# A change to a kernel

A Trainium2 kernel in raw Bass. Each change is traced through the code before it is run; then its result is given, and at the end why.

## The inputs

The reference program's inputs, by name, type and shape:

~~~text
x: float32 [8, 1024, 512]
cond_1024: float32 [8, 512]
L0_cond_base_layer: float32 [512, 512]
L0_cond_w1: float32 [512, 512]
L0_cond_b1: float32 [512]
L0_cond_w2: float32 [512, 8192]
L0_cond_b2: float32 [8192]
L0_cond_ln_g: float32 [512]
L0_cond_ln_b: float32 [512]
L1_cond_weight: float32 [512, 512]
~~~

## The kernel

This version passes the check below. Parts that the changes do not touch are left out, as marked.

~~~python
from contextlib import ExitStack
import concourse.bass as bass
from concourse import mybir
ALU = mybir.AluOpType
ACT = mybir.ActivationFunctionType
F32 = mybir.dt.float32
F32R = mybir.dt.float32r
P = 128
B = 8
T = 1024
D = 512
RANK = 8
KC = D // P
HALVES = 2
TH = T // HALVES
UNITS = 16
STORED = 5
BANKS = 4
RTMP = 2
LN_EPS = 1e-5
D_EPS = 1e-8
YS_SCALE = float(D) ** -0.5
STREAMS = 7
PAIRS = 4
RAW = 6
X_RING = 4
Q_RING = 8
FAST = (1, 3, 4, 5, 6, 7)
STEPS = (("a11", "b11", 0, True), ("a12", "b21", 2, True), ("s2", "t2", 0, False), ("s3", "t3", 2, True),
         ("s1", "t1", 0, False), ("s4", "b22", 0, False), ("a22", "t4", 2, False))
X_QUARTER = {"b11": (0, 0), "b21": (0, 1), "b12": (1, 0), "b22": (1, 1)}
X_LAST = {(0, 0): "t1", (0, 1): "t4", (1, 0): "t3", (1, 1): "b22", "sum": "t2"}
X_HOME = {"b11": (0, 0), "b21": (0, 1), "b22": (1, 1), "t1": (0, 0), "t3": (1, 0), "t4": (0, 1), "t2": "sum"}
X_LOADS = (((1, 0), (0, 0), (0, 1), (1, 1)), ((0, 0), (0, 1), (1, 0), (1, 1)))
Q_HOME = {"a11": (0, 0), "a12": (0, 1), "a22": (1, 1), "s2": (0, 0), "s3": (1, 0), "s4": (0, 1), "s1": "sum"}
ORDER = (1, 3, 0, 5, 6, 7)
NO = {b: i for i, b in enumerate(ORDER)}
FIRST = 3
PAIR = (2, 4)
PAIR_SLOT = {"b11": 0, "b21": 1, "t2": 2, "t3": 3, "t1": 4, "b22": 0, "t4": 1}
PAIR_T = ("b11", "b21", "t2", "t1", "t3", "b22", "t4")
PAIR_S = ("s1", "s3", "s2", "s4")
LATE_AT = {(3, 4): (5, 0), (3, 5): (5, 1), (3, 6): (5, 2), (4, 0): (5, 3), (4, 4): (6, 0), (4, 5): (6, 1),
           (4, 6): (6, 2), (5, 0): (6, 3), (5, 5): (7, 0), (5, 6): (7, 1), (6, 0): (7, 2), (6, 1): (7, 3)}
W2_AFTER = {(1, 2): 7, ("pair", 1): 5, ("pair", 4): 4}
W2_HOME = (0, 1, 2, 3, 4, 5, 6, 0, 1, 2, 3, 4, 0, 1, 2, 3)
def cond_residual_kernel(nc, xT, condp, w0T, w0n, w1n, wm, w2u, b2q, out):
    ctx = ExitStack()
    with ctx:
        def sb(name, shape, dt=F32):
            return ctx.enter_context(nc.sbuf_tensor(name, shape, dt))
        def sem(name):
            return ctx.enter_context(nc.semaphore(name))
        base = sb("base", [P, STORED, KC, D])
        w0s = sb("w0s", [P, 2, KC, D], F32R)
        qs = sb("qs", [P, Q_RING, 2, D], F32R)
# ... lines 57 to 84 left out
        d_row = nc.dram_tensor("d_row", (P, KC), F32).ap()
# ... lines 86 to 94 left out
        def pair_t(x):
            at = PAIR_SLOT[x]
            return xs[:, at] if at < X_RING else qs[:, 6:8]
        def w0_quarter(i, j):
            return w0raw[:, 2 * j:2 * j + 2, 2 * P * i:2 * P * i + 2 * P]
        s_raw = {"s1": s1_raw, "s3": w0_quarter(1, 0), "s2": w0_quarter(0, 0), "s4": w0_quarter(0, 1)}
        def w1_part(i, j, k):
            return w1s[:, 2 * i + k, 2 * P * j:2 * P * j + 2 * P]
        def pair_block(o, j):
            return base[:, PAIR[0] - 1:PAIR[1]:PAIR[1] - PAIR[0], o, 2 * P * j:2 * P * j + 2 * P]
# ... lines 105 to 108 left out
        tiles = [ctx.enter_context(nc.psum_tensor(f"tile{i}", [P, D], F32)) for i in range(BANKS)]
        acc2 = ctx.enter_context(nc.psum_tensor("acc2", [P, D], F32))
        spare = ctx.enter_context(nc.psum_tensor("spare", [P, D], F32))
        aux = [ctx.enter_context(nc.psum_tensor(f"aux{i}", [P, D], F32)) for i in range(2)]
# ... lines 113 to 179 left out
        t3_added = sem("t3_added")
# ... lines 181 to 195 left out
        EARLY = FIRST * KC
# ... lines 197 to 241 left out
        def x_raw(b, home):
            return raw[raw_at[b, home]]
        def raw_loaded(engine, b, home):
            engine.wait_ge(x_loaded[raw_at[b, home]], 16 * raw_loads[b, home])
        def x_slot(b, x):
            return xs[:, x_op[b, x] % X_RING]
        def q_slot(b, q):
            return qs[:, q_op[b, q] % Q_RING]
        def q_raw(b, home):
            if home == "sum":
                return q_sum[:]
            i, j = home
            return base[:, (b - 1) % STORED, 2 * j:2 * j + 2, 2 * P * i:2 * P * i + 2 * P]
        def late_fast(b):
            return KC * len([f for f in FAST if STORED <= f <= b])
        def keep(b, cc):
            return (b - 1) * KC + cc + 1
        def rs_free(engine, b, kc):
            if b == 0:
                return
            if b > FIRST:
                engine.wait_ge(r_used, 3 * b)
            elif kc < KC - 1:
                engine.wait_ge(r_used, 3 * (b - 1) + kc + 1)
            else:
                engine.wait_ge(tile_done, b * KC)
        block = ctx.enter_context(nc.Block())
        @block.sync
        def _(sp):
            def load_w2(unit):
                at = W2_HOME[unit]
                if at in W2_HOME[:unit]:
                    sp.wait_ge(acc2_steps, max(u for u in range(unit) if W2_HOME[u] == at) + 1)
                elif at == 5:
                    sp.wait_ge(h_turned, 1)
                elif at == 6:
                    sp.wait_ge(h_done, 1)
                sp.dma_start(streams[at], w2u[unit]).then_inc(w2_loaded[at], 16)
            def load_x(b, h, cp):
                at = raw_at[b, (h, cp)]
                if raw_after[b, (h, cp)]:
                    sp.wait_ge(x_lo, raw_after[b, (h, cp)])
                else:
                    sp.wait_ge(acc2_steps, UNITS)
                sp.dma_start(raw[at], xT[b, h, cp]).then_inc(x_loaded[at], 16)
# ... lines 287 to 298 left out
            sp.dma_start(b2s, b2q).then_inc(b2_loaded, 16)
            sp.wait_ge(t_lo, len(PAIR_T))
            sp.dma_start(w0nat, w0n).then_inc(w0n_loaded, 16)
            def store_block(b, name, slot):
                h, oh = int(name[2]) - 1, int(name[1]) - 1
                sp.wait_ge(block_out, dve_no[b, name, 1])
                sp.dma_start(out[b, h, oh], pairs[:, slot]).then_inc(stored[slot], 16)
# ... lines 306 to 330 left out
        def _(pool):
# ... lines 332 to 343 left out
            for c in range(2):
                for g in range(2):
                    for q in range(2):
                        src = ident[:, q * 64:(q + 1) * 64].rearrange("p (r b) -> p r b", b=B)[:, :, 4 * g:4 * g + 4]
                        dst = perm[:, 2 * c + g].rearrange("p (u v r b) -> p u v r b", u=2, v=2, b=4)
                        for i in range(2):
                            at = dst[:, q, i] if c else dst[:, i, q]
                            nc.gpsimd.tensor_copy(at, src).then_inc(perm_ready, 1)
            def add_t3(b):
                raw_loaded(pool, b, (1, 0))
                nc.gpsimd.dma_start(x_raw(b, (1, 0)), xT[b, 1, 1], accum_op=ALU.add).then_inc(t3_added, 16)
            def add_t1(b):
                pool.wait_ge(x_lo, x_op[b, "b11"] + 1)
                pool.wait_ge(x_stepped, 2 * FAST.index(b) + 1)
                nc.gpsimd.dma_start(x_raw(b, (0, 0)), xT[b, 1, 0], accum_op=ALU.add).then_inc(t1_added, 16)
            def masked(b):
                if b < 4:
                    pool.wait_ge(squared, 1)
                else:
                    pool.wait_ge(squared, 2)
                if b == 2:
                    pool.wait_ge(tile_done, EARLY)
                elif b > 2:
                    pool.wait_ge(ac_done, keep(b - 2, KC - 1))
                nc.gpsimd.tensor_scalar(amk[:, b % 2], asq[:, b // 4].bitcast(F32), mask[:, 0, b % 4:b % 4 + 1], None,
                                        ALU.mult).then_inc(amk_ready, 1)
            pool.wait_ge(mask_ready, 1)
            masked(0)
            masked(1)
            masked(2)
            add_t3(1)
            masked(3)
            add_t1(1)
            masked(4)
            add_t3(3)
            masked(5)
            add_t1(3)
            masked(6)
            add_t3(4)
            add_t1(4)
            add_t3(5)
            masked(7)
            add_t1(5)
            add_t3(6)
            add_t1(6)
            add_t3(7)
            add_t1(7)
        @block.scalar
        def _(act):
            nc.scalar.dma_start(w0raw[:, 0], w0T[:, 0]).then_inc(w0_loaded[0], 16)
            act.wait_ge(pool_step, 1)
            nc.scalar.activation(lns[:, 15, 0:1], ones[:, 0:1], ACT.Sqrt)
            def w0_high(kc):
                act.wait_ge(w0_eyed, kc + 1)
                nc.scalar.copy(w0s[:, 0, kc], w0raw[:, kc]).then_inc(w0_hi, 1)
            def r_high(b, kc):
                act.wait_ge(r_eyed, b * KC + kc + 1)
                rs_free(act, b, kc)
                nc.scalar.copy(rs[:, kc, 0], rtmp[:, kc % RTMP]).then_inc(r_hi, 1)
            def evacuate_base(b, chunks=range(KC)):
                for cc in chunks:
                    act.wait_ge(tile_done, b * KC + cc + 1)
                    nc.scalar.copy(base[:, ORDER[b] - 1, cc, :], tiles[cc][:]).then_inc(bank_free, 1)
            def w1_square(kc):
                act.wait_ge(w1_loaded[kc], 16)
                nc.scalar.activation(w1sq[:, kc], w1s[:, kc], ACT.Square).then_inc(w1sq_ready, 1)
            w0_high(0)
            r_high(0, 0)
            w1_square(0)
            act.wait_ge(ln_step, 5)
            nc.scalar.activation(lns[:, 12, 0:B], lns[:, 2, 0:B], ACT.Sqrt).then_inc(ln_root, 1)
            w1_square(1)
            w0_high(1)
            r_high(0, 1)
            w1_square(2)
            w1_square(3)
            w0_high(2)
            r_high(0, 2)
            w0_high(3)
            r_high(0, 3)
            act.wait_ge(d2_done, 1)
            nc.scalar.copy(d2_rows, aux[1][:, 0:P]).then_inc(d2_copied, 1)
# ... lines 426 to 431 left out
            nc.scalar.dma_start(d_row, dinv[:, ORDER[0]]).then_inc(d_gathered, 16)
            r_high(1, 0)
            r_high(1, 1)
            evacuate_base(0, (0, 1))
            act.wait_ge(z_ready, 1)
# ... lines 437 to 444 left out
            def pair_scale(x, i, j):
                for k in range(2):
                    for g, batch in enumerate(PAIR):
                        nc.scalar.activation(pair_raw[x][:, k, 2 * P * g:2 * P * g + 2 * P], w1_part(i, j, k), ACT.Copy,
                                             scale=ys[:, batch, 2 * i + k:2 * i + k + 1]).then_inc(t_scaled, 1)
            def t_high(x):
                nc.scalar.copy(pair_t(x)[:, 0], pair_raw[x]).then_inc(t_hi, 1)
            def pair_evacuate(name, j, oh, h):
                for m in range(2):
                    act.wait_ge(pair_done, 2 * j + m + 1)
                    nc.scalar.copy(pair_block(2 * oh + m, h),
                                   tiles[m][:].rearrange("p (g n) -> p g n", g=2)).then_inc(pair_copied, 1)
# ... lines 457 to 486 left out
            pair_evacuate("c", 4, 1, 1)
            def x_high(b, x):
                home = X_HOME[x] if b in FAST else x
                if b in FAST and x in ("t2", "t4"):
                    act.wait_ge(x_stepped, 2 * FAST.index(b) + (1 if x == "t2" else 2))
                elif b in FAST and x[0] == "t":
                    act.wait_ge(t3_added if x == "t3" else t1_added, 16 * (FAST.index(b) + 1))
                else:
                    raw_loaded(act, b, home)
                if x_op[b, x] >= X_RING:
                    act.wait_ge(tile_done, x_used[x_op[b, x] - X_RING])
                nc.scalar.copy(x_slot(b, x)[:, 0], x_raw(b, home)).then_inc(x_hi, 1)
            def squared_rows(to, g, bank, n):
                act.wait_ge(perm_done, n)
                nc.scalar.copy(to[:, g], bank[:]).then_inc(squared, 1)
            def q_high(b, q):
                if b == 0:
                    act.wait_ge(tile_done, EARLY - KC + q + 1)
                    src = tiles[q][:]
                elif b in FAST:
                    if Q_HOME[q] == "sum" or q[0] == "s":
                        act.wait_ge(q_stepped, 4 * FAST.index(b) + {"s1": 1, "s3": 2, "s2": 3, "s4": 4}[q])
                    elif b < STORED:
                        act.wait_ge(p_summed, keep(b, KC - 1))
                    else:
                        act.wait_ge(late_kept, late_fast(b) - (2 if q == "a11" else 0))
                    src = q_raw(b, Q_HOME[q])
                else:
                    act.wait_ge(p_summed, keep(b, q))
                    src = base[:, b - 1, q, :]
                if q_op[b, q] >= Q_RING:
                    act.wait_ge(tile_done, q_used[q_op[b, q] - Q_RING])
                to = q_slot(b, q)[:, 0]
                if b in FAST:
                    to = to.rearrange("p (k n) -> p k n", k=2)
                nc.scalar.copy(to, src).then_inc(p_hi, 1)
            def r_scaled_ahead(b, kc):
                act.wait_ge(r_lo, NO[b] * KC + kc + 1 - RTMP)
                nc.scalar.activation(rtmp[:, kc % RTMP], w1s[:, kc], ACT.Copy,
                                     scale=ys[:, b, kc:kc + 1]).then_inc(r_scaled, 1)
# ... lines 527 to 531 left out
            pair_evacuate("c12", 5, 0, 1)
            r_scaled_ahead(STORED, 0)
            r_scaled_ahead(STORED, 1)
            act.wait_ge(c_done, 1)
            nc.scalar.copy(c_part, aux[1][64:128, :]).then_inc(c_halved, 1)
# ... lines 537 to 541 left out
            squared_rows(csq, 1, aux[0], 4)
            x_high(0, (0, 0))
            x_high(0, (0, 1))
            for cc in range(KC):
                q_high(0, cc)
            def evacuate_out(b, h, o):
                slot = 2 * h + o // 2
                act.wait_ge(tile_done, tile_no[b, h, o])
                if o % 2 == 0 and b > 0:
                    act.wait_ge(stored[slot], 16 * b)
                nc.scalar.activation(pairs[:, slot, o % 2], tiles[o][:], ACT.Copy,
                                     scale=dts[:, b, o:o + 1]).then_inc(bank_free, 1)
                alone = (b, slot) == (B - 1, PAIRS - 1)
                if o % 2 == 1 or alone:
                    part = slice(o % 2, o % 2 + 1) if alone else slice(0, 2)
                    act.wait_ge(bank_free, act_no[b, h, o])
                    nc.scalar.dma_start(out[b, h, o // 2, :, part], pairs[:, slot, part]).then_inc(stored[slot], 16)
            def evacuate_block(b, name, j, slot, oh):
                for m in range(2):
                    act.wait_ge(tile_done, tile_no[b, j, m])
                    if m == 0:
                        act.wait_ge(stored[slot], 16 * b)
                    o = 2 * oh + m
                    by = dts_neg if name in ("c", "c12") else dts
                    nc.scalar.activation(pairs[:, slot, m], tiles[m][:], ACT.Copy,
                                         scale=by[:, b, o:o + 1]).then_inc(bank_free, 1)
            def keep_late(b, j):
                if (b, j) in LATE_AT:
                    n, cc = LATE_AT[b, j]
                    act.wait_ge(ac_done, keep(n, cc))
                    nc.scalar.copy(base[:, (n - 1) % STORED, cc], ranks[cc][:]).then_inc(late_kept, 1)
            def plain_batch(b):
                n = b + 1
                x_high(b, (1, 0))
                if b > 0:
                    r_high(NO[STORED], 0)
                    r_high(NO[STORED], 1)
                evacuate_out(b, 0, 0)
                x_high(b, (1, 1))
                if b > 0:
                    r_scaled_ahead(STORED, 2)
                    r_scaled_ahead(STORED, 3)
                evacuate_out(b, 0, 1)
                if b > 0:
                    r_high(NO[STORED], 2)
                    r_high(NO[STORED], 3)
                evacuate_out(b, 0, 2)
                evacuate_out(b, 0, 3)
                q_high(n, "a11")
                q_high(n, "a12")
                x_high(n, "b11")
                evacuate_out(b, 1, 0)
                x_high(n, "b21")
                evacuate_out(b, 1, 1)
                q_high(n, "s2")
                q_high(n, "s3")
                evacuate_out(b, 1, 2)
                evacuate_out(b, 1, 3)
            def store_last_quarter(b):
                act.wait_ge(bank_free, act_no[b, "c12", 1])
                nc.scalar.dma_start(out[b, 1, 0], pairs[:, 3]).then_inc(stored[3], 16)
            def fast_batch(b):
                n = b + 1
                late = n + 1 if STORED <= n < B - 1 else None
                keep_late(b - 1, 6)
                if b - 1 not in FAST:
                    x_high(b, "t2")
                    q_high(b, "s1")
                evacuate_block(b, "a", 0, 0, 0)
                x_high(b, "t3")
                q_high(b, "s4")
                q_high(b, "a22")
                keep_late(b, 0)
                if late:
                    r_high(NO[late], 0)
                    r_high(NO[late], 1)
                x_high(b, "t1")
                keep_late(b, 1)
                if late:
                    r_scaled_ahead(late, 2)
                    r_scaled_ahead(late, 3)
                if b == B - 2:
                    q_high(n, "a11")
                    q_high(n, "a12")
                x_high(b, "b22")
                evacuate_block(b, "b", 2, 1, 1)
                if late:
                    r_high(NO[late], 2)
                    r_high(NO[late], 3)
                x_high(b, "t4")
                if n not in FAST:
                    if n < B:
                        q_high(n, 0)
                        q_high(n, 1)
                    evacuate_block(b, "c", 4, 2, 1)
                    if n < B:
                        x_high(n, (0, 0))
                        q_high(n, 2)
                        q_high(n, 3)
                        x_high(n, (0, 1))
                    evacuate_block(b, "c12", 5, 3, 0)
                    store_last_quarter(b)
                    return
                if b < B - 2:
                    q_high(n, "a11")
                x_high(n, "b11")
                evacuate_block(b, "c", 4, 2, 1)
                x_high(n, "b21")
                keep_late(b, 4)
                if b < B - 2:
                    q_high(n, "a12")
                evacuate_block(b, "c12", 5, 3, 0)
                store_last_quarter(b)
                x_high(n, "t2")
                q_high(n, "s2")
                q_high(n, "s3")
                q_high(n, "s1")
                keep_late(b, 5)
                if STORED < n + 2 < B:
                    r_scaled_ahead(n + 2, 0)
                    r_scaled_ahead(n + 2, 1)
            for b in range(B):
                if b in FAST:
                    fast_batch(b)
                else:
                    plain_batch(b)
        @block.vector
        def _(dve):
            small = [0]
            def step(instruction):
                small[0] += 1
                instruction.then_inc(ln_step, 1)
                dve.wait_ge(ln_step, small[0])
            turn = [0]
            def d_next(instruction):
                turn[0] += 1
                instruction.then_inc(d_step, 1)
                dve.wait_ge(d_step, turn[0])
            def row(i, n=KC * B):
                return lns[:, i, 0:n]
            def by_chunk(i):
                return lns[:, i].rearrange("p (k b) -> p k b", k=KC)
            def turned(i):
                return aux[0][:, i * P:(i + 1) * P].rearrange("p (k c) -> p k c", k=KC)[:, :, 0:B]
            def over_chunks(i):
                return lns[:, i, 0:B].rearrange("p (k b) -> p k b", k=1).to_broadcast([P, KC, B])
            def over_partitions(i):
                return row(i, B).rearrange("p (b o) -> p b o", o=1)
            dve.wait_ge(cond_loaded, 16)
            step(nc.vector.tensor_reduce(over_partitions(14), cond.rearrange("p k b -> p b k"),
                                         mybir.AxisListType.X, ALU.add))
            nc.vector.tensor_scalar(ys[:].rearrange("p b k -> p k b"), cond, YS_SCALE, None,
                                    ALU.mult).then_inc(ys_ready, 1)
            dve.wait_ge(ys_ready, 1)
# ... lines 696 to 698 left out
            dve.wait_ge(sum_done, 1)
            step(nc.vector.tensor_scalar(row(0, B), aux[0][:, 0:B], 1.0 / D, None, ALU.mult))
            step(nc.vector.tensor_tensor(by_chunk(1), cond, over_chunks(0), ALU.subtract))
            nc.vector.tensor_tensor(row(5), row(1), row(1), ALU.mult).then_inc(ln_step, 1)
# ... lines 703 to 706 left out
            def add_two(kc):
                dve.wait_ge(w0_loaded[kc], 16)
                blk = w0raw[:, kc, kc * P:(kc + 1) * P]
                nc.vector.scalar_tensor_tensor(blk, ident[:], 2.0, blk, ALU.mult, ALU.add).then_inc(w0_eyed, 1)
            def w0_low(kc):
                dve.wait_ge(w0_hi, kc + 1)
                nc.vector.tensor_tensor(w0s[:, 1, kc], w0raw[:, kc], w0s[:, 0, kc].bitcast(F32),
                                        ALU.subtract).then_inc(w0_lo, 1)
            def r_scale(b, kc):
                n = b * KC + kc
                slot = rtmp[:, kc % RTMP]
                if n >= RTMP:
                    dve.wait_ge(r_lo, n + 1 - RTMP)
                scaled = nc.vector.tensor_scalar(slot, w1s[:, kc], ys[:, ORDER[b], kc:kc + 1], None, ALU.mult)
                if b == 0:
                    scaled.then_inc(r_eyed, 1)
                    return
                scaled.then_inc(r_scaled, 1)
                r_eye(b, kc)
            def r_eye(b, kc):
                n = b * KC + kc
                slot = rtmp[:, kc % RTMP]
                dve.wait_ge(r_scaled, n - KC + 1)
                blk = slot[:, kc * P:(kc + 1) * P]
                nc.vector.scalar_tensor_tensor(blk, ident[:], dinv[:, ORDER[b], kc:kc + 1], blk, ALU.mult,
                                               ALU.add).then_inc(r_eyed, 1)
            def r_low(b, kc):
                dve.wait_ge(r_hi, b * KC + kc + 1)
                nc.vector.tensor_tensor(rs[:, kc, 1], rtmp[:, kc % RTMP], rs[:, kc, 0].bitcast(F32),
                                        ALU.subtract).then_inc(r_lo, 1)
            def r_build(b):
                r_scale(b, 0)
                r_scale(b, 1)
                r_low(b, 0)
                r_scale(b, 2)
                r_low(b, 1)
                r_scale(b, 3)
                r_low(b, 2)
                r_low(b, 3)
# ... lines 746 to 805 left out
            nc.vector.tensor_reduce(mask[:, 0], sel3.rearrange("p q b -> p b q"), mybir.AxisListType.X,
                                    ALU.add).then_inc(mask_ready, 1)
            nc.vector.tensor_scalar(dts_neg[:], dts[:], -1.0, None, ALU.mult).then_inc(dts_turned, 1)
            dve.wait_ge(dts_turned, 1)
            def t_low(x):
                dve.wait_ge(t_hi, PAIR_T.index(x) + 1)
                nc.vector.tensor_tensor(pair_t(x)[:, 1], pair_raw[x], pair_t(x)[:, 0].bitcast(F32),
                                        ALU.subtract).then_inc(t_lo, 1)
            def pair_eyes(x, i):
                for k in range(2):
                    for g, batch in enumerate(PAIR):
                        blk = pair_raw[x][:, k, 2 * P * g + P * k:2 * P * g + P * k + P]
                        nc.vector.scalar_tensor_tensor(blk, ident[:], dinv[:, batch, 2 * i + k:2 * i + k + 1], blk,
                                                       ALU.mult, ALU.add).then_inc(t_eyed, 1)
            def pair_less(x, i, j, what):
                for k in range(2):
                    for g, batch in enumerate(PAIR):
                        cols = slice(2 * P * g, 2 * P * g + 2 * P)
                        nc.vector.scalar_tensor_tensor(pair_raw[x][:, k, cols], w1_part(i, j, k),
                                                       ys[:, batch, 2 * i + k:2 * i + k + 1], pair_raw[what][:, k, cols],
                                                       ALU.mult, ALU.subtract).then_inc(t_stepped, 1)
            def pair_add(name, j, copied, oh, h):
                for m in range(2):
                    dve.wait_ge(pair_done, 2 * j + m + 1)
                    dve.wait_ge(pair_copied, copied + m + 1)
                    to = pair_block(2 * oh + m, h)
                    nc.vector.tensor_tensor(to, tiles[2 + m][:].rearrange("p (g n) -> p g n", g=2), to,
                                            ALU.add).then_inc(pair_added, 1)
# ... lines 834 to 866 left out
            t_low("t4")
            dve.wait_ge(t_lo, len(PAIR_T))
            r_build(2)
            pair_add("c22", 3, 4, 1, 1)
            def fix_first(cc):
                dve.wait_ge(w0n_loaded, 16)
                blk = w0nat[:, cc, cc * P:(cc + 1) * P]
                nc.vector.scalar_tensor_tensor(blk, ident[:], 2.0, blk, ALU.mult, ALU.add).then_inc(first_fixed, 1)
                dve.wait_ge(first_fixed, 3 * cc + 1)
                dve.wait_ge(d_spread, 16)
                blk = w0nat[:, cc].rearrange("p (k q) -> p k q", k=KC)
                nc.vector.tensor_tensor(blk, d_rows_all.rearrange("p (q k) -> p k q", k=KC), blk,
                                        ALU.mult).then_inc(first_fixed, 1)
                dve.wait_ge(first_fixed, 3 * cc + 2)
                dve.wait_ge(bank_free, cc + 1)
                nc.vector.tensor_tensor(base[:, 0, cc], base[:, 0, cc], w0nat[:, cc], ALU.add).then_inc(first_fixed, 1)
            def x_low(b, x):
                home = X_HOME[x] if b in FAST else x
                dve.wait_ge(x_hi, x_op[b, x] + 1)
                nc.vector.tensor_tensor(x_slot(b, x)[:, 1], x_raw(b, home), x_slot(b, x)[:, 0].bitcast(F32),
                                        ALU.subtract).then_inc(x_lo, 1)
            def x_sums(b):
                x_sums_first(b)
                x_sums_last(b)
            def x_sums_first(b):
                if raw_after[b, "sum"]:
                    dve.wait_ge(x_lo, raw_after[b, "sum"])
                raw_loaded(dve, b, (0, 0))
                dve.wait_ge(t3_added, 16 * (FAST.index(b) + 1))
                nc.vector.tensor_tensor(x_raw(b, "sum"), x_raw(b, (1, 0)), x_raw(b, (0, 0)),
                                        ALU.add).then_inc(x_stepped, 1)
            def x_sums_last(b):
                dve.wait_ge(x_stepped, 2 * FAST.index(b) + 1)
                dve.wait_ge(x_lo, x_op[b, "b21"] + 1)
                nc.vector.tensor_tensor(x_raw(b, (0, 1)), x_raw(b, (0, 1)), x_raw(b, "sum"),
                                        ALU.add).then_inc(x_stepped, 1)
            def q_sums_first(b):
                if b < STORED:
                    dve.wait_ge(p_summed, keep(b, KC - 1))
                a11, a21, a22 = [q_raw(b, k) for k in ((0, 0), (1, 0), (1, 1))]
                nc.vector.tensor_tensor(q_raw(b, "sum"), a22, a21, ALU.subtract).then_inc(q_stepped, 1)
                nc.vector.tensor_tensor(a21, a11, a21, ALU.subtract).then_inc(q_stepped, 1)
            def q_sums_last(b):
                n = 4 * FAST.index(b)
                a11, a12 = q_raw(b, (0, 0)), q_raw(b, (0, 1))
                dve.wait_ge(q_stepped, n + 1)
                nc.vector.scalar_tensor_tensor(a11, q_raw(b, "sum"), -1.0, a11, ALU.mult,
                                               ALU.subtract).then_inc(q_stepped, 1)
                dve.wait_ge(q_stepped, n + 3)
                nc.vector.scalar_tensor_tensor(a12, a12, -1.0, a11, ALU.mult,
                                               ALU.subtract).then_inc(q_stepped, 1)
            def columns(to, by):
                return nc.vector.tensor_tensor(to[:].rearrange("p k (r b) -> p k r b", b=B),
                                               aux[0][:, 0:KC * 64].rearrange("p (k r b) -> p k r b", k=KC, b=B),
                                               by[:].rearrange("p b (k o) -> p k o b", o=1)
                                               .to_broadcast([P, KC, RANK, B]), ALU.mult)
# ... lines 923 to 931 left out
            columns(dib, dinv).then_inc(cols_ready, 1)
            fix_first(0)
            dve.wait_ge(c_halved, 1)
            nc.vector.tensor_tensor(ct, aux[1][0:64, :], c_part, ALU.add).then_inc(c_step, 1)
            dve.wait_ge(c_hi, 1)
            nc.vector.tensor_tensor(csp[64:128, :], ct, csp[0:64, :].bitcast(F32), ALU.subtract).then_inc(c_lo, 1)
            fix_first(1)
            x_low(0, (0, 0))
            x_low(0, (0, 1))
            def p_sum(b, cc):
                if b == ORDER[0]:
                    dve.wait_ge(first_fixed, 3 * cc + 3)
                dve.wait_ge(ac_done, keep(b, cc))
                if b in PAIR:
                    dve.wait_ge(pair_copied, 8)
                    dve.wait_ge(pair_added, 6)
                else:
                    dve.wait_ge(bank_free, NO[b] * KC + cc + 1)
                nc.vector.tensor_tensor(base[:, b - 1, cc, :], ranks[cc][:], base[:, b - 1, cc, :],
                                        ALU.add).then_inc(p_summed, 1)
            def q_low(b, q):
                dve.wait_ge(p_hi, q_op[b, q] + 1)
                to, hi = q_slot(b, q)[:, 1], q_slot(b, q)[:, 0].bitcast(F32)
                if b in FAST:
                    src = q_raw(b, Q_HOME[q])
                    to, hi = [a.rearrange("p (k n) -> p k n", k=2) for a in (to, hi)]
                else:
                    src = tiles[q][:] if b == 0 else base[:, b - 1, q, :]
                nc.vector.tensor_tensor(to, src, hi, ALU.subtract).then_inc(p_lo, 1)
            def finish_block(b, name, j, part, slot, oh):
                for m in range(2):
                    dve.wait_ge(tile_done, tile_no[b, j, m])
                    dve.wait_ge(bank_free, act_no[b, part, m])
                    to = pairs[:, slot, m]
                    o = 2 * oh + m
                    by = dts_neg if name == "c22" else dts
                    nc.vector.scalar_tensor_tensor(to, tiles[2 + m][:], by[:, b, o:o + 1], to, ALU.mult,
                                                   ALU.add).then_inc(block_out, 1)
            for cc in range(KC):
                q_low(0, cc)
            def plain_batch(b):
                n = b + 1
                x_low(b, (1, 0))
                if b > 0:
                    r_eye(NO[STORED], 0)
                    r_eye(NO[STORED], 1)
                    r_low(NO[STORED], 0)
                    r_low(NO[STORED], 1)
                x_low(b, (1, 1))
                if b == 0:
                    fix_first(2)
                    fix_first(3)
                else:
                    r_eye(NO[STORED], 2)
                    r_eye(NO[STORED], 3)
                    r_low(NO[STORED], 2)
                    r_low(NO[STORED], 3)
                for cc in range(KC):
                    p_sum(n, cc)
                q_sums_first(n)
                q_low(n, "a11")
                q_low(n, "a12")
                q_sums_last(n)
                x_low(n, "b11")
                x_low(n, "b21")
                x_sums(n)
                q_low(n, "s2")
                q_low(n, "s3")
                for cc in range(KC):
                    p_sum(n + 1, cc)
            def fast_pair(b):
                n = b + 1
                if b < B - 2:
                    if n >= STORED:
                        dve.wait_ge(late_kept, late_fast(n))
                    q_low(n, "a11")
                x_low(n, "b11")
                x_sums_first(n)
                if b < B - 2:
                    q_sums_first(n)
                finish_block(b, "c22", 3, "c", 2, 1)
                x_low(n, "b21")
                x_sums_last(n)
                if b < B - 2:
                    q_low(n, "a12")
                    q_sums_last(n)
                if (b, 5) in LATE_AT:
                    x_low(n, "t2")
                    q_low(n, "s2")
                    q_low(n, "s3")
                    q_low(n, "s1")
                    finish_block(b, "c21", 6, "b", 1, 1)
                else:
                    finish_block(b, "c21", 6, "b", 1, 1)
                    x_low(n, "t2")
                    q_low(n, "s2")
                    q_low(n, "s3")
                    q_low(n, "s1")
            def fast_batch(b):
                n = b + 1
                late = n + 1 if STORED <= n < B - 1 else None
                if b - 1 not in FAST:
                    x_low(b, "t2")
                    q_low(b, "s1")
                if late:
                    r_eye(NO[late], 0)
                    r_eye(NO[late], 1)
                    r_low(NO[late], 0)
                    r_low(NO[late], 1)
                finish_block(b, "c11", 1, "a", 0, 0)
                x_low(b, "t3")
                if late:
                    r_eye(NO[late], 2)
                    r_eye(NO[late], 3)
                x_low(b, "t1")
                if late:
                    r_low(NO[late], 2)
                    r_low(NO[late], 3)
                q_low(b, "s4")
                q_low(b, "a22")
                if b == B - 2:
                    dve.wait_ge(late_kept, late_fast(n))
                    q_sums_first(n)
                    q_low(n, "a11")
                    q_low(n, "a12")
                    q_sums_last(n)
                x_low(b, "b22")
                x_low(b, "t4")
                if n in FAST:
                    fast_pair(b)
                    return
                if n < B:
                    q_low(n, 0)
                    q_low(n, 1)
                finish_block(b, "c22", 3, "c", 2, 1)
                if n < B:
                    x_low(n, (0, 0))
                    q_low(n, 2)
                    q_low(n, 3)
                    x_low(n, (0, 1))
                finish_block(b, "c21", 6, "b", 1, 1)
            for b in range(B):
                if b in FAST:
                    fast_batch(b)
                else:
                    plain_batch(b)
        @block.tensor
        def _(pe):
            pe.wait_ge(pool_step, 1)
            def warm_up(n):
                for _ in range(n):
                    nc.tensor.matmul(tiles[BANKS - 1][:, 0:P], ones[:], ones[:], start=True, stop=True)
            def narrow(at, small, wide, ready=None):
                for kc in range(KC):
                    if ready:
                        pe.wait_ge(ready, kc + 1)
                    for g in range(KC):
                        last = nc.tensor.matmul(aux[1][32 * g:32 * g + 32, at * P:(at + 1) * P], small[:, kc],
                                                wide[:, kc, g * P:(g + 1) * P], start=kc == 0, stop=kc == KC - 1,
                                                skip_group_check=True)
                return last
# ... lines 1093 to 1101 left out
            def w2_unit():
                u = units[0]
                units[0] += 1
                pe.wait_ge(hz_ready, u // 4 + 1)
                pe.wait_ge(w2_loaded[W2_HOME[u]], 16 * W2_HOME[:u + 1].count(W2_HOME[u]))
                for g in range(4):
                    last = nc.tensor.matmul(acc2[32 * g:32 * g + 32, :], hz[:, u // 4, u % 4], streams[W2_HOME[u]][:, g, :],
                                            start=u == 0, stop=True, skip_group_check=True)
                last.then_inc(acc2_steps, 1)
            def first_base(between):
                for kc in range(KC):
                    for u, v in ((0, 0), (1, 0), (0, 1)):
                        if (u, v) == (0, 0):
                            pe.wait_ge(w0_hi, kc + 1)
                            pe.wait_ge(r_hi, kc + 1)
                        elif v:
                            pe.wait_ge(r_lo, kc + 1)
                        else:
                            pe.wait_ge(w0_lo, kc + 1)
                        for cc in range(KC):
                            last = nc.tensor.matmul(tiles[cc][:], w0s[:, u, kc, cc * P:(cc + 1) * P], rs[:, kc, v],
                                                    start=kc == 0 and (u, v) == (0, 0),
                                                    stop=kc == KC - 1 and (u, v) == (0, 1))
                            if kc == KC - 1 and v:
# ... lines 1126 to 1145 left out
            def rank_free(b, cc):
                if b > STORED:
                    pe.wait_ge(late_kept, late_fast(b - 1) - KC + cc + 1)
                elif b > 1:
                    pe.wait_ge(p_summed, keep(b - 1, cc))
                elif cc == KC - 1:
                    pe.wait_ge(first_fixed, 3 * KC)
            def rank_tile(b, cc, start=True):
                pe.wait_ge(amk_ready, b + 1)
                return nc.tensor.matmul((ranks[cc] if b else tiles[cc])[:], amk[:, b % 2, cc * P:(cc + 1) * P],
                                        csq[:, b // 4], start=start, stop=True)
            def rank(b, cc):
                rank_free(b, cc)
                rank_tile(b, cc).then_inc(ac_done, 1)
            def late_base(b, cc):
                rank_free(b, cc)
                cols = slice(cc * P, (cc + 1) * P)
                for kc in range(KC):
                    if cc == 0:
                        pe.wait_ge(r_lo, NO[b] * KC + kc + 1)
                    for u, v in ((0, 0), (0, 1), (1, 0)):
                        last = nc.tensor.matmul(ranks[cc][:], w0s[:, u, kc, cols], rs[:, kc, v],
                                                start=kc == 0 and (u, v) == (0, 0), stop=False)
                if cc == KC - 1:
                    last.then_inc(r_used, 3)
                rank_tile(b, cc, start=False).then_inc(ac_done, 1)
            def permute(bank, which, rows):
                nc.tensor.matmul(bank[:], perm[:, which], rows, start=True, stop=True).then_inc(perm_done, 1)
# ... lines 1174 to 1188 left out
            def with_w2(b, kc):
                if (b, kc) == (1, 0):
                    pe.wait_ge(consts_ready, 3)
                for _ in range(W2_AFTER.get((b, kc), 0)):
                    w2_unit()
                if (b, kc) == ("pair", len(STEPS) - 1):
                    pe.wait_ge(ab_ready, 1)
                    for c in range(KC):
                        last = nc.tensor.transpose(aux[0][:, c * 64:(c + 1) * 64], ab[0:64, c * P:(c + 1) * P],
                                                   ident[0:64, 0:64])
                    last.then_inc(bt_done, 1)
            def pair_left(q, u, k, m):
                if q[0] == "s":
                    return qs[:, PAIR_S.index(q), u, 2 * P * k + P * m:2 * P * k + P * m + P]
                i, j = int(q[1]) - 1, int(q[2]) - 1
                return w0s[:, u, 2 * j + k, 2 * P * i + P * m:2 * P * i + P * m + P]
# ... lines 1205 to 1250 left out
            for kc in range(KC):
# ... lines 1252 to 1254 left out
                for cc in range(KC):
# ... lines 1256 to 1261 left out
                    for u, v in ((0, 0), (0, 1), (1, 0)):
                        last = nc.tensor.matmul(tiles[cc][:], w0s[:, u, kc, cols], rs[:, kc, v],
                                                start=kc == 0 and (u, v) == (0, 0), stop=False)
                    if kc == KC - 1:
                        rank_tile(0, cc, start=False).then_inc(tile_done, 1)
                    elif cc == KC - 1:
                        last.then_inc(r_used, 1)
                with_chain(kc)
            def bank_ready(b, j, m):
                at = j + m
                if b == 0:
                    pe.wait_ge(p_lo, at + 1)
                elif b - 1 in FAST:
                    pe.wait_ge(*((bank_free, act_no[b - 1, "c12", at]) if at < 2
                                 else (block_out, dve_no[b - 1, "c21", at - 2])))
                else:
                    pe.wait_ge(bank_free, act_no[b - 1, 1, at])
            def plain_batch(b):
                n = b + 1
                for h in range(HALVES):
                    for o in range(KC):
                        if h == 0:
                            bank_ready(b, o, 0)
                        else:
                            pe.wait_ge(bank_free, act_no[b, 0, o])
                        cols = slice(o * P, (o + 1) * P)
                        for cc in range(KC):
                            if o == 0:
                                pe.wait_ge(x_lo, x_op[b, (h, cc // 2)] + 1)
                                if h == 0:
                                    pe.wait_ge(p_lo, q_op[b, cc] + 1)
                            for u, v in ((0, 0), (0, 1), (1, 0)):
                                last = nc.tensor.matmul(tiles[o][:], q_slot(b, cc)[:, u, cols],
                                                        x_slot(b, (h, cc // 2))[:, v, cc % 2],
                                                        start=cc == 0 and (u, v) == (0, 0),
                                                        stop=cc == KC - 1 and (u, v) == (1, 0))
                        last.then_inc(tile_done, 1)
                        if h == 0:
                            rank(n, o)
                        elif h == 1:
                            rank(n + 1, o)
            given = {2: "a", 3: "c11", 4: "b", 5: "c", 6: "c22"}
            def fast_batch(b):
                n = b + 1
                for j, (q, x, bank, opens) in enumerate(STEPS):
                    pe.wait_ge(x_lo, x_op[b, x] + 1)
                    pe.wait_ge(p_lo, q_op[b, q] + 1)
                    for m in range(2):
                        if j < 2:
                            bank_ready(b, bank, m)
                        elif bank == 0:
                            pe.wait_ge(bank_free, act_no[b, given[j], m])
                        else:
                            pe.wait_ge(block_out, dve_no[b, given[j], m])
                        for k in range(2):
                            cols = slice(k * 2 * P + m * P, k * 2 * P + (m + 1) * P)
                            for u, v in ((0, 0), (0, 1), (1, 0)):
                                last = nc.tensor.matmul(tiles[bank + m][:], q_slot(b, q)[:, u, cols],
                                                        x_slot(b, x)[:, v, k],
                                                        start=opens and k == 0 and (u, v) == (0, 0),
                                                        stop=k == 1 and (u, v) == (1, 0), skip_group_check=True)
                        last.then_inc(tile_done, 1)
                    if (b, j) in LATE_AT:
                        late_base(*LATE_AT[b, j])
            for b in range(B):
                if b in FAST:
                    fast_batch(b)
                else:
                    plain_batch(b)
def kernel(**inputs):
    import numpy as np
    import concourse.bacc as bacc
    from concourse.bass_utils import run_bass_kernel_spmd
    def chunked(a):
        return np.ascontiguousarray(a.reshape(KC, P, -1).transpose(1, 0, 2))
    def columns(a):
        return np.ascontiguousarray(a.reshape(KC, P).T)
# ... lines 1339 to 1357 left out
    aps = {k: nc.dram_tensor(f"in_{k}", v.shape, F32, kind="ExternalInput").ap() for k, v in arrays.items()}
    out = nc.dram_tensor("out", (B, HALVES, 2, P, 2, TH), F32, kind="ExternalOutput").ap()
# ... lines 1360 to 1363 left out
~~~

## The check

Each version is built for the chip and then run in the instruction-level simulator with its race detector on. The run must end, and the outputs must be finite and agree with the reference within bounds. A version can fail by a data race, a semaphore race, a deadlock, NaN or inf, wrong values, a read of memory that it has not written, or a refusal by the build. The simulator fills memory that was never written with NaN and refuses most reads of bytes that still belong to an earlier tile.

## Change 1, to the kernel above

~~~diff
--- before.py
+++ after.py
@@ -25,7 +25,7 @@
 RAW = 6
 X_RING = 4
 Q_RING = 8
-FAST = (1, 3, 4, 5, 6, 7)
+FAST = tuple(range(1, B))
 STEPS = (("a11", "b11", 0, True), ("a12", "b21", 2, True), ("s2", "t2", 0, False), ("s3", "t3", 2, True),
          ("s1", "t1", 0, False), ("s4", "b22", 0, False), ("a22", "t4", 2, False))
 X_QUARTER = {"b11": (0, 0), "b21": (0, 1), "b12": (1, 0), "b22": (1, 1)}
@@ -40,8 +40,9 @@
 PAIR_SLOT = {"b11": 0, "b21": 1, "t2": 2, "t3": 3, "t1": 4, "b22": 0, "t4": 1}
 PAIR_T = ("b11", "b21", "t2", "t1", "t3", "b22", "t4")
 PAIR_S = ("s1", "s3", "s2", "s4")
-LATE_AT = {(3, 4): (5, 0), (3, 5): (5, 1), (3, 6): (5, 2), (4, 0): (5, 3), (4, 4): (6, 0), (4, 5): (6, 1),
-           (4, 6): (6, 2), (5, 0): (6, 3), (5, 5): (7, 0), (5, 6): (7, 1), (6, 0): (7, 2), (6, 1): (7, 3)}
+LATE_AT = {(2, 5): (5, 0), (2, 6): (5, 1), (3, 0): (5, 2), (3, 1): (5, 3), (3, 5): (6, 0), (3, 6): (6, 1),
+           (4, 5): (6, 2), (4, 6): (6, 3), (5, 5): (7, 0), (5, 6): (7, 1), (6, 0): (7, 2), (6, 1): (7, 3)}
+RIGHT_IN = {2: 5, 3: 6, 5: 7}
 W2_AFTER = {(1, 2): 7, ("pair", 1): 5, ("pair", 4): 4}
 W2_HOME = (0, 1, 2, 3, 4, 5, 6, 0, 1, 2, 3, 4, 0, 1, 2, 3)
 def cond_residual_kernel(nc, xT, condp, w0T, w0n, w1n, wm, w2u, b2q, out):
@@ -373,16 +374,18 @@
             masked(2)
             add_t3(1)
             masked(3)
+            add_t3(2)
             add_t1(1)
             masked(4)
+            add_t1(2)
             add_t3(3)
             masked(5)
+            masked(6)
             add_t1(3)
-            masked(6)
             add_t3(4)
+            masked(7)
             add_t1(4)
             add_t3(5)
-            masked(7)
             add_t1(5)
             add_t3(6)
             add_t1(6)
@@ -573,20 +576,10 @@
             def plain_batch(b):
                 n = b + 1
                 x_high(b, (1, 0))
-                if b > 0:
-                    r_high(NO[STORED], 0)
-                    r_high(NO[STORED], 1)
                 evacuate_out(b, 0, 0)
                 x_high(b, (1, 1))
-                if b > 0:
-                    r_scaled_ahead(STORED, 2)
-                    r_scaled_ahead(STORED, 3)
-                evacuate_out(b, 0, 1)
-                if b > 0:
-                    r_high(NO[STORED], 2)
-                    r_high(NO[STORED], 3)
-                evacuate_out(b, 0, 2)
-                evacuate_out(b, 0, 3)
+                for o in range(1, KC):
+                    evacuate_out(b, 0, o)
                 q_high(n, "a11")
                 q_high(n, "a12")
                 x_high(n, "b11")
@@ -602,7 +595,7 @@
                 nc.scalar.dma_start(out[b, 1, 0], pairs[:, 3]).then_inc(stored[3], 16)
             def fast_batch(b):
                 n = b + 1
-                late = n + 1 if STORED <= n < B - 1 else None
+                late = RIGHT_IN.get(b)
                 keep_late(b - 1, 6)
                 if b - 1 not in FAST:
                     x_high(b, "t2")
@@ -629,16 +622,8 @@
                     r_high(NO[late], 2)
                     r_high(NO[late], 3)
                 x_high(b, "t4")
-                if n not in FAST:
-                    if n < B:
-                        q_high(n, 0)
-                        q_high(n, 1)
+                if n == B:
                     evacuate_block(b, "c", 4, 2, 1)
-                    if n < B:
-                        x_high(n, (0, 0))
-                        q_high(n, 2)
-                        q_high(n, 3)
-                        x_high(n, (0, 1))
                     evacuate_block(b, "c12", 5, 3, 0)
                     store_last_quarter(b)
                     return
@@ -657,9 +642,9 @@
                 q_high(n, "s3")
                 q_high(n, "s1")
                 keep_late(b, 5)
-                if STORED < n + 2 < B:
-                    r_scaled_ahead(n + 2, 0)
-                    r_scaled_ahead(n + 2, 1)
+                if n in RIGHT_IN and b > 1:
+                    r_scaled_ahead(RIGHT_IN[n], 0)
+                    r_scaled_ahead(RIGHT_IN[n], 1)
             for b in range(B):
                 if b in FAST:
                     fast_batch(b)
@@ -972,20 +957,9 @@
             def plain_batch(b):
                 n = b + 1
                 x_low(b, (1, 0))
-                if b > 0:
-                    r_eye(NO[STORED], 0)
-                    r_eye(NO[STORED], 1)
-                    r_low(NO[STORED], 0)
-                    r_low(NO[STORED], 1)
                 x_low(b, (1, 1))
-                if b == 0:
-                    fix_first(2)
-                    fix_first(3)
-                else:
-                    r_eye(NO[STORED], 2)
-                    r_eye(NO[STORED], 3)
-                    r_low(NO[STORED], 2)
-                    r_low(NO[STORED], 3)
+                fix_first(2)
+                fix_first(3)
                 for cc in range(KC):
                     p_sum(n, cc)
                 q_sums_first(n)
@@ -1029,10 +1003,13 @@
                     q_low(n, "s1")
             def fast_batch(b):
                 n = b + 1
-                late = n + 1 if STORED <= n < B - 1 else None
+                late = RIGHT_IN.get(b)
                 if b - 1 not in FAST:
                     x_low(b, "t2")
                     q_low(b, "s1")
+                if b == 2:
+                    for cc in range(KC):
+                        p_sum(3, cc)
                 if late:
                     r_eye(NO[late], 0)
                     r_eye(NO[late], 1)
@@ -1049,6 +1026,9 @@
                     r_low(NO[late], 3)
                 q_low(b, "s4")
                 q_low(b, "a22")
+                if b == 2:
+                    for cc in range(KC):
+                        p_sum(4, cc)
                 if b == B - 2:
                     dve.wait_ge(late_kept, late_fast(n))
                     q_sums_first(n)
@@ -1057,18 +1037,10 @@
                     q_sums_last(n)
                 x_low(b, "b22")
                 x_low(b, "t4")
-                if n in FAST:
+                if n < B:
                     fast_pair(b)
                     return
-                if n < B:
-                    q_low(n, 0)
-                    q_low(n, 1)
                 finish_block(b, "c22", 3, "c", 2, 1)
-                if n < B:
-                    x_low(n, (0, 0))
-                    q_low(n, 2)
-                    q_low(n, 3)
-                    x_low(n, (0, 1))
                 finish_block(b, "c21", 6, "b", 1, 1)
             for b in range(B):
                 if b in FAST:
@@ -1296,10 +1268,7 @@
                                                         start=cc == 0 and (u, v) == (0, 0),
                                                         stop=cc == KC - 1 and (u, v) == (1, 0))
                         last.then_inc(tile_done, 1)
-                        if h == 0:
-                            rank(n, o)
-                        elif h == 1:
-                            rank(n + 1, o)
+                        rank(h + 1, o)
             given = {2: "a", 3: "c11", 4: "b", 5: "c", 6: "c22"}
             def fast_batch(b):
                 n = b + 1
@@ -1321,6 +1290,10 @@
                                                         start=opens and k == 0 and (u, v) == (0, 0),
                                                         stop=k == 1 and (u, v) == (1, 0), skip_group_check=True)
                         last.then_inc(tile_done, 1)
+                    if b == 1 and j >= len(STEPS) - KC:
+                        rank(3, j - len(STEPS) + KC)
+                    elif b == 2 and j < KC:
+                        rank(4, j)
                     if (b, j) in LATE_AT:
                         late_base(*LATE_AT[b, j])
             for b in range(B):
~~~

### Trace

1. The hunks in order.
   - `FAST` becomes 1..7, so batch 2 turns fast and `FAST.index(b)` becomes `b - 1`.
   - `LATE_AT` moves the late bases of 5 and 6. `RIGHT_IN` names the batch in which each late right operand is built.
   - Pool: `add_t3(2)` goes in before `add_t1(1)`, `add_t1(2)` goes in after `masked(4)`, and `masked(6)` and `masked(7)` move (semaphores `t3_added`, `t1_added`, `amk_ready`).
   - ACT: `plain_batch` loses its `r_high` and `r_scaled_ahead` calls; `fast_batch` uses `RIGHT_IN`; the plain-successor tail goes.
   - DVE: the same removals; `p_sum(3)` and `p_sum(4)` move into `fast_batch(2)`.
   - PE: `plain_batch` does rank 1 and 2 only; `rank(3, ·)` goes to batch 1 steps 3..6 and `rank(4, ·)` to batch 2 steps 0..3.

2. Order of `ac_done`. The PE issues rank 1 and 2 (8), rank 3 in batch 1 (12), rank 4 after steps 0..3 of batch 2 (16), then late 5 at (2,5), (2,6), (3,0), (3,1) (20), late 6 at (3,5), (3,6), (4,5), (4,6) (24), late 7 at (5,5), (5,6), (6,0), (6,1) (28). This matches `keep(b, cc)`. ACT's `keep_late` calls visit steps 6 of the previous batch, 0, 1, 4 and 5, so every key is met once and in this order.

3. Does `p_sum` in batch 2 form a cycle? `p_sum(3, cc)` waits for `ac_done` 9..12, which batch 1 step 6 completes; that step needs `finish_block(1, "c22")`, earlier on DVE. `rank(4, j)` needs `p_summed` 9..12, done at the start of DVE's batch 2. `p_sum(4, 3)` needs `ac_done` 16, after step 3, whose `t3` and `c11` DVE has already issued. `late_base(5, 0)` after step 5 needs `p_summed` 13. `x_low(2, "b22")`, needed by step 5, stands behind `p_sum(4)`, which needs only step 3. No cycle there.

4. Right operand of 5. `NO[5]` is 3, so `late_base(5, 0)` waits `r_lo` 13..16. ACT does `r_high(3, 0)` and `r_high(3, 1)`, then `r_scaled_ahead(5, 2)`, which waits `r_lo` 13, given by DVE's `r_low(3, 0)`. `r_high(3, 2)` follows `evacuate_block(2, "b", 2, …)`, which of batch 2's steps needs step 2 only. DVE's `r_low(3, 3)` precedes `q_low(2, "s4")`, so step 5 is not needed for it. For 6, `rs_free` waits `r_used` 12, that is 9 early plus 3 at (3,1); its `r_high` in batch 3 comes after `keep_late(3, 0)`.

5. That last wait deserves a check: ACT in batch 3 waits at `r_high(4, 0)` for (3,1), before `x_high(3, "t1")`. Step 1 of batch 3 needs `b21` and `a12`, already made in batch 2, and `late_base(5, 3)` needs `p_summed` 16. It progresses. For 7 in batch 5, `r_used` 15 comes at (4,6), which is earlier still.

6. Buffers. `keep_late` for 6 writes base slot 0, batch 1's, during batch 3; for 7 it writes slot 1 during batches 5 and 6, after batch 2's reads, which the PE's `p_lo` waits follow. `q_sum` for batch 2 is written on DVE after `q_low(1, "s1")`. `amk`: `masked(5)`, `masked(6)` and `masked(7)` wait `ac_done` 12, 16 and 20, each the last use of that half. These hold.

7. Pool order for deadlock. With `RAW = 6`, the four raws of batch 0 are freed by `x_lo` 1..4. Batch 1 needs four loads and a sum, five raws, so one is left for (2,(1,0)), the first in batch 2's load order. The allocator itself is left out, but this count needs no release by `t1` of batch 1. So `add_t3(2)` ahead of `add_t1(1)` need not hang.

8. The same fact raises another question: can `add_t3(1)` and `add_t3(2)` both be in flight on `t3_added`? `add_t3` only does `raw_loaded(pool, b, (1, 0))` and then `.then_inc(t3_added, 16)`. Between them stands `masked(3)`, which waits `ac_done` 4, given by `rank(1, 3)` in the first half of batch 0. That says nothing of the DMA.

9. The readers of the first count are DVE's `dve.wait_ge(t3_added, 16 * (FAST.index(b) + 1))` with value 16 in `x_sums_first(1)`, and ACT's `x_high(1, "t3")`, also 16. DVE reaches its wait after `x_low(0, (1, 1))`, the two fixes, `p_sum(1)`, `x_low(1, "b11")` and `x_low(1, "b21")`, so at `x_lo` 6. The load of (2,(1,0)) needs about `x_lo` 4 by step 7, so its arrival does not imply that DVE has passed the wait. `add_t3(2)` can be issued while `add_t3(1)` is not known to be complete.

10. What ordered it before? In the old list `add_t1(1)` stood between `add_t3(1)` and `add_t3(3)`, and `add_t1` waits `x_stepped >= 2 * FAST.index(b) + 1`. `x_stepped` 1 comes only after DVE has passed `t3_added` 16, so the next addition began after the first had landed. The new list takes that wait out of the path for exactly one pair, 1 and 2.

11. Does the shared Pool queue close it? The Trainium skill's DMA page says that a DMA's completion is counted by up to 16 engines finishing independently, that two DMAs in flight on one semaphore let a wait pass early, and that one queue does not order completions. So value 16 can be composed of increments of both DMAs, and `x_sums_first(1)` could read a raw whose addition has not wholly landed.

12. Remaining pairs. `add_t3(3)` follows `add_t1(2)`, which waits `x_stepped` 3, after `t3_added` 32. `add_t1(2)` waits the same 3, which DVE reaches after `x_low(1, "t1")`, hence after `t1_added` 16. From `add_t3(4)` on, each follows the previous batch's `add_t1`. Only the pair 1 and 2 is open.

13. Weighing. The banks, late bases and right operands close on the printed lines; raw slot tables and SP's load loop are left out, and an allocation that held (2,(1,0)) back to `x_lo` 7 would order the pair. Six raws make that unlikely. A checker that orders same-queue DMA completions would also hide it. The likeliest first failure is a semaphore race on `t3_added`; the associated data race would be the same fault seen second.

Verdict before the run: it fails with a semaphore race (chance of passing: 34 in 100).

### Result

The version failed with a semaphore race.

~~~text
SemaphoreRace: DVE (I-1327) waits for semaphore $186 t3_added >= 16, which can be met by Pool (I-244) (incremented it to 16) and also by Pool (I-249) (incremented it to 32): on hardware the wait may pass after either.
~~~

## Trying a fix

Steps 8 to 11 found this: DVE's `t3_added` wait for 16 in `x_sums_first(1)` can be met by Pool I-244, likely `add_t3(1)`, or I-249, likely `add_t3(2)`. The second addition must follow `add_t1(1)`, whose `x_stepped` wait supplies the missing order.

~~~diff
--- before.py
+++ after.py
@@ -375,6 +375,6 @@
             add_t3(1)
             masked(3)
+            add_t1(1)
             add_t3(2)
-            add_t1(1)
             masked(4)
             add_t1(2)
~~~

`add_t1(1)` waits for `x_stepped` 1, which DVE gives only after `t3_added` 16, so the second addition cannot supply that count. The moved line delays only Pool: `add_t1(1)` does not need batch 2's addition, and `x_sums_first(2)`, which does, comes later. No cycle shows. The remaining risk is a second fault in the moved late bases, right operands or the left-out raw and store schedules; the printed waits favour a pass. Chance of passing: 73 in 100.

The patched version passed the check.

The run confirms that placing `add_t1(1)` before `add_t3(2)` cures the fault by real order; the patched version was not run on a chip. It gives up issuing the second addition ahead of `add_t1(1)`. "delays only Pool" is too narrow: the addition itself may start later, and `x_sums_first(2)` waits for it. The forecast's doubt about left-out schedules did not come true here. No other printed place needs the same mend.

## Why change 1 failed

On one counting semaphore, a later DMA must be ordered after the wait for the earlier count, or after the increments that this wait counts. `add_t3` itself supplies neither. The starting kernel had that order from `add_t1(1)`, which waits for `x_stepped` 1.

The values on a chip could be wrong too (not run): on the Trainium skill's DMA page, two DMAs in flight can fill one count early, and the sum could then read an incomplete addition.

The trace in hindsight. The trace's verdict was right, and by the real cause. Steps 8 to 10 decided it.

Step 6 is false in one place: `keep_late` for 6 does not all run "during batch 3". ACT's calls for (3, 5), (3, 6), (4, 5) and (4, 6) fall in batches 3, 4, 4 and 5.

Steps 7 and 9 guessed at the raw slots, whose tables are left out. The message settles the doubt in step 13: the second addition is not held back behind the wait.

To carry over. When DMAs that share a counting semaphore are added or reordered, and something waits for an earlier count, check that each later one is issued only after some wait or an explicit drain proves that the earlier count was reached; a compute instruction between them does not do that unless its wait depends on the earlier DMA's completion.
